# A change to a kernel

A Trainium2 kernel in Tile. Each change is traced through the code before it is run; then its result is given, and at the end why.

## The inputs

From the reference program:

~~~python
kernel_name = 'mk_conv_seq_d2_conv_nchw64_a5f704'
~~~

The reference program's inputs, by name, type and shape:

~~~text
x: float32 [8, 64, 64, 64]
L0_conv_wq: float32 [64, 64]
L0_conv_bq: float32 [64]
L0_conv_wk: float32 [64, 64]
L0_conv_bk: float32 [64]
L0_conv_wv: float32 [64, 64]
L0_conv_bv: float32 [64]
L1_conv_move1: float32 [1, 64, 1, 1]
L1_conv_w1: float32 [64, 64, 1, 1]
L1_conv_cb1: float32 [64]
L1_conv_gamma1: float32 [64]
L1_conv_beta1: float32 [64]
L1_conv_rm1: float32 [64]
L1_conv_rv1: float32 [64]
L1_conv_move3: float32 [1, 64, 1, 1]
L1_conv_w3: float32 [64, 64, 3, 3]
L1_conv_cb3: float32 [64]
L1_conv_gamma3: float32 [64]
L1_conv_beta3: float32 [64]
L1_conv_rm3: float32 [64]
L1_conv_rv3: float32 [64]
L1_conv_move5: float32 [1, 64, 1, 1]
L1_conv_w5: float32 [64, 64, 5, 5]
L1_conv_cb5: float32 [64]
L1_conv_gamma5: float32 [64]
L1_conv_beta5: float32 [64]
L1_conv_rm5: float32 [64]
L1_conv_rv5: float32 [64]
L1_conv_gw: float32 [64, 16]
L1_conv_gb: float32 [64]
~~~

## The kernel

This version passes the check below.

~~~python
from contextlib import ExitStack
import concourse.bass as bass
import concourse.tile as tile
from concourse import mybir
from concourse._compat import with_exitstack
from concourse.masks import make_identity
F32 = mybir.dt.float32
BF16 = mybir.dt.bfloat16
I32 = mybir.dt.int32
AF = mybir.ActivationFunctionType
ALU = mybir.AluOpType
AX = mybir.AxisListType
PSUM = bass.MemoryType.PSUM
P = 128
C = 64
HH = 64
N = HH * HH
KS = (1, 3, 5)
QB = 512
NQ = N // QB
NK = N // P
ROWS = QB // HH
H = C
BN_EPS = 1e-5
TAPS = [[(r, c) for r in range(k) for c in range(k)] for k in KS]
FIRST = [0, 1, 10, 35]
LOW, HIGH = 1e-20, 1e20
@with_exitstack
def conv_seq_kernel(ctx, tc, x, wq, wk, wv, vecs, w1, w3, w5, wtap, gw, out):
    nc = tc.nc
    n_pairs = x.shape[0] * x.shape[1] // P
    xf = x.rearrange("b c h w -> (b c) (h w)")
    of = out.rearrange("b c h w -> (b c) (h w)")
    img = [slice(0, C), slice(C, P)]
    cp = ctx.enter_context(tc.tile_pool(name="const", bufs=1))
    xp = ctx.enter_context(tc.tile_pool(name="xp", bufs=2))
    bp = ctx.enter_context(tc.tile_pool(name="blocks", bufs=10))
    ep = ctx.enter_context(tc.tile_pool(name="ep", bufs=4))
    fp = ctx.enter_context(tc.tile_pool(name="fp", bufs=1))
    sm = ctx.enter_context(tc.tile_pool(name="small", bufs=2))
    ps_s = ctx.enter_context(tc.tile_pool(name="ps_s", bufs=2, space=PSUM))
    ps_a = ctx.enter_context(tc.tile_pool(name="ps_a", bufs=1, space=PSUM))
    ps_m = ctx.enter_context(tc.tile_pool(name="ps_m", bufs=2, space=PSUM))
    def m_tile(name):
        return ps_m.tile([P, QB], F32, tag="m", name=name)
    def load_x(name, rows, queues=(nc.sync,)):
        xt = xp.tile([P, N], F32, tag="x", name=f"x_{name}")
        for c in range(4):
            cols = bass.ts(c, N // 4)
            queues[c % len(queues)].dma_start(out=xt[:, cols], in_=xf[rows, cols])
        return xt
    wq_s = cp.tile([P, P], F32, tag="wq", name="wq_s")
    wk_s = cp.tile([P, P], F32, tag="wk", name="wk_s")
    wv_s = cp.tile([P, P], F32, tag="wv", name="wv_s")
    gw_s = cp.tile([P, P], F32, tag="gw", name="gw_s")
    vec = cp.tile([P, 21], F32, tag="vec", name="vec")
    w_all = xp.tile([P, 35 * C], F32, tag="x", name="w_all")
    nc.scalar.dma_start(out=wq_s, in_=wq)
    nc.sync.dma_start(out=wk_s, in_=wk)
    xt = load_x("0", slice(0, P), (nc.sync, nc.scalar))
    nc.sync.dma_start(out=vec, in_=vecs)
    nc.scalar.dma_start(out=wv_s, in_=wv)
    w_tap = xp.tile([P, FIRST[3], C], F32, tag="v", name="w_tap")
    taps = [slice(0, C), slice(C, 10 * C), slice(10 * C, 35 * C)]
    for n in (2, 1, 0):
        for h in range(2):
            nc.sync.dma_start(
                out=w_all[img[h], taps[n]], in_=(w1, w3, w5)[n].rearrange("o i a b -> o (i a b)")
            )
    for h in range(2):
        nc.sync.dma_start(out=w_tap[img[h]], in_=wtap)
    nc.sync.dma_start(out=gw_s, in_=gw)
    move, cb, gamma = vec[:, 0:3], vec[:, 3:6], vec[:, 6:9]
    beta, rm, rv = vec[:, 9:12], vec[:, 12:15], vec[:, 15:18]
    bq_s, bv_s, gb_s = vec[:, 18:19], vec[:, 19:20], vec[:, 20:21]
    ones = cp.tile([P, P], F32, tag="ones", name="ones")
    nc.vector.memset(ones, 1.0)
    ident = cp.tile([P, P], F32, tag="ident", name="ident")
    make_identity(nc, ident)
    wu = cp.tile([P, P], F32, tag="wu", name="wu")
    nc.gpsimd.memset(wu, 0.0)
    fit = cp.tile([P, 2, n_pairs * (NQ + 1)], F32, tag="fit", name="fit")
    lim = cp.tile([P, 3], F32, tag="lim", name="lim")
    nc.vector.memset(lim[:, 0:1], -LOW)
    nc.vector.memset(lim[:, 1:2], HIGH)
    wt = cp.tile([P, FIRST[3], C], BF16, tag="wt", name="wt")
    pads = [k // 2 for k in KS]
    sy = [[]] + [
        [cp.tile([P, HH + k - 1, HH + k - 1], BF16, tag=f"s{k}{o}", name=f"s{k}{o}") for o in range(2)]
        for k in KS[1:]
    ]
    for t, pad in [(t, pad) for ts, pad in zip(sy, pads) for t in ts]:
        nc.gpsimd.memset(t[:, 0:pad, :], 0.0)
        nc.gpsimd.memset(t[:, HH + pad :, :], 0.0)
        nc.gpsimd.memset(t[:, pad : HH + pad, 0:pad], 0.0)
        nc.gpsimd.memset(t[:, pad : HH + pad, HH + pad :], 0.0)
    mm = cp.tile([P, P], F32, tag="mm", name="mm")
    kb = cp.tile([P, 1], F32, tag="kb", name="kb")
    bv2 = cp.tile([P, 1], F32, tag="bv2", name="bv2")
    ngb = cp.tile([P, 1], F32, tag="ngb", name="ngb")
    inv = cp.tile([P, 3], F32, tag="inv", name="inv")
    def warm(n):
        t = ps_s.tile([P, 2, QB], F32, tag="s", name="warm")[:, 0, :]
        for _ in range(n):
            nc.tensor.matmul(t[:, 0:P], ones, ones, start=True, stop=True)
    def projection():
        t = m_tile("mm_p")
        nc.tensor.matmul(t[:, 0:P], wq_s, wk_s, start=True, stop=True)
        nc.vector.tensor_copy(mm, t[:, 0:P])
    def key_bias():
        t = m_tile("kb_p")
        nc.tensor.matmul(t[:, 0:1], wk_s, bq_s, start=True, stop=True)
        nc.vector.tensor_copy(kb, t[:, 0:1])
    def vectors():
        nc.vector.tensor_scalar(inv, rv, BN_EPS, None, ALU.add)
        nc.vector.tensor_scalar(bv2, bv_s, 2.0, None, ALU.mult)
        nc.vector.tensor_scalar(ngb, gb_s, -1.0, None, ALU.mult)
        nc.scalar.activation(inv, inv, AF.Sqrt)
        nc.scalar.activation(lim[:, 2:3], ones[:, 0:1], AF.Exp)
    sf = cp.tile([P, 3], F32, tag="sf", name="sf")
    nm = cp.tile([P, 3], F32, tag="nm", name="nm")
    def weight_mean(n):
        one = slice(n, n + 1)
        nc.vector.tensor_reduce(nm[:, one], w_all[:, taps[n]], AX.X, ALU.add, negate=True)
        nc.vector.tensor_scalar(nm[:, one], nm[:, one], 1.0 / (C * KS[n] ** 2), None, ALU.mult)
    def weight_scale(n):
        one = slice(n, n + 1)
        nc.vector.tensor_reduce(
            sf[:, one], w_all[:, taps[n]], AX.X, ALU.add, apply_absolute_value=True
        )
        nc.vector.tensor_scalar(sf[:, one], sf[:, one], 1.0 / (C * KS[n] ** 2), None, ALU.mult)
    scale = cp.tile([P, 3], F32, tag="scale", name="scale")
    sh3 = cp.tile([P, 3], F32, tag="sh3", name="sh3")
    shift = cp.tile([P, 1], F32, tag="shift", name="shift")
    def norms():
        nc.vector.reciprocal(inv, inv)
        nc.vector.tensor_tensor(inv, inv, gamma, ALU.mult)
        nc.vector.tensor_tensor(scale, inv, sf, ALU.mult)
        nc.vector.tensor_tensor(sh3, cb, rm, ALU.subtract)
        nc.vector.tensor_tensor(sh3, sh3, inv, ALU.mult)
        nc.vector.tensor_tensor(sh3, sh3, beta, ALU.add)
        nc.vector.tensor_reduce(shift, sh3, AX.X, ALU.add)
    diag = cp.tile([C, 3, C], F32, tag="diag", name="diag")
    nmb = cp.tile([P, 3, C], F32, tag="nmb", name="nmb")
    def mean_rows():
        for n in range(3):
            nc.vector.tensor_scalar(diag[:, n, :], ident[0:C, 0:C], nm[0:C, n : n + 1], None, ALU.mult)
    def mean_rows_out():
        pm = m_tile("nmb_p")
        nc.tensor.matmul(
            pm[:, 0 : 3 * C], ones[0:C, :], diag.rearrange("p n c -> p (n c)"), start=True, stop=True
        )
        nc.vector.tensor_copy(nmb, pm[:, 0 : 3 * C].rearrange("p (n c) -> p n c", c=C))
    def centre(n):
        ws = w_tap[:, FIRST[n] : FIRST[n + 1], :]
        nc.vector.tensor_tensor(
            ws, ws, nmb[:, n : n + 1, :].broadcast_to([P, len(TAPS[n]), C]), ALU.add
        )
    def weight_signs(n):
        nc.scalar.activation(
            wt[:, FIRST[n] : FIRST[n + 1], :], w_tap[:, FIRST[n] : FIRST[n + 1], :], AF.Sign
        )
    class Pair:
        def __init__(self, name, xt):
            self.name, self.x = name, xt
            self.xs = sm.tile([P, 8], F32, tag="xs", name=f"xs_{name}")
            self.q, self.x2, self.s, self.y1, self.acc = {}, {}, {}, {}, {}
            self.es, self.r, self.joint = {}, {}, None
        def tile(self, pool, tag, i, shape=(P, QB), dtype=F32):
            return pool.tile(list(shape), dtype, tag=tag, name=f"{tag}_{self.name}_{i}")
        def mean_part(self, c, cols, scalar=False):
            if scalar:
                junk = ep.tile([P, N // 4], F32, tag="e", name=f"mean_{self.name}_{c}")
                nc.scalar.activation(
                    junk[:, 0 : cols.stop - cols.start],
                    self.x[:, cols],
                    AF.Identity,
                    accum_out=self.xs[:, c : c + 1],
                )
            else:
                nc.vector.tensor_reduce(self.xs[:, c : c + 1], self.x[:, cols], AX.X, ALU.add)
        def mean_scores(self, parts=4):
            xm = self.tile(sm, "xm", 0, (P, 1))
            nc.vector.tensor_reduce(xm, self.xs[:, 0:parts], AX.X, ALU.add)
            self.pm = m_tile(f"pm_{self.name}")
            nc.tensor.matmul(self.pm[:, 0:1], mm, xm, start=True, stop=True)
        def mean_scores_out(self):
            self.mx = self.tile(sm, "mx", 0, (P, 1))
            nc.vector.tensor_scalar(self.mx, self.pm[:, 0:1], 1.0 / N, None, ALU.mult)
            self.nmx = self.tile(sm, "nmx", 0, (P, 1))
            nc.vector.tensor_scalar(self.nmx, self.pm[:, 0:1], -1.0 / N, None, ALU.mult)
        def value_weights(self):
            self.v = self.tile(xp, "v", 0, (P, NK, P))
            wx = self.wx = self.tile(sm, "wx", 0, (P, C + 1))
            for b in range(2):
                nc.vector.tensor_copy(wx[img[b], 0:C], wv_s[img[b], img[b]])
            nc.vector.tensor_tensor(wx[:, C : C + 1], self.mx, kb, ALU.add)
        def values(self, g, unary=True):
            pv = ps_s.tile([P, 2, QB], F32, tag="s", name=f"pv_{self.name}_{g}")
            w = C + 1
            for i in range(4):
                for h in range(2):
                    for b in range(2):
                        nc.tensor.matmul(
                            pv[img[h], b, i * w : (i + 1) * w],
                            self.x[img[b], bass.ds((4 * g + i) * P + h * H, H)],
                            self.wx[img[b], :],
                            start=True,
                            stop=True,
                        )
            pvv = pv[:, :, 0 : 4 * w].rearrange("p b (t c) -> p b t c", c=w)
            nc.scalar.copy(
                self.v[:, 4 * g : 4 * g + 4, :].rearrange("p t (b c) -> p b t c", b=2),
                pvv[:, :, :, 0:C],
            )
            if unary:
                if g == 0:
                    self.eu = self.tile(sm, "eu", 0, (P, 2, NK))
                nc.scalar.activation(
                    self.eu[:, :, 4 * g : 4 * g + 4], pvv[:, :, :, C], AF.Exp
                )
        def unary_part(self, g):
            t = self.tile(sm, "cl", g)
            tv = t.rearrange("p (t b c) -> p b t c", b=2, c=C)
            nc.vector.tensor_tensor(
                tv,
                self.v[:, 4 * g : 4 * g + 4, :].rearrange("p t (b c) -> p b t c", b=2),
                self.eu[:, :, 4 * g : 4 * g + 4].unsqueeze(3).broadcast_to([P, 2, 4, C]),
                ALU.mult,
            )
            if g == 0:
                self.vu = t
            else:
                if g == 1:
                    old, self.vu = self.vu, self.tile(fp, "vu", 0)
                else:
                    old = self.vu
                nc.vector.tensor_tensor(self.vu, old, t, ALU.add)
        def unary_sum(self):
            su = self.tile(sm, "su2", 0, (P, 2))
            nc.vector.tensor_reduce(su, self.eu, AX.X, ALU.add)
            self.eub = self.tile(sm, "cl", "s")[:, 0:P]
            for b in range(2):
                nc.vector.tensor_scalar(self.eub[:, img[b]], ones[:, 0:C], su[:, b : b + 1], None, ALU.mult)
        def unary_end(self):
            po = self.po = m_tile(f"po_{self.name}")
            for t in range(4):
                nc.tensor.matmul(
                    po[:, 0:1], self.vu[:, bass.ts(t, P)], ones[:, 0:1], start=(t == 0), stop=(t == 3)
                )
            nc.tensor.matmul(po[:, 1:2], self.eub, ones[:, 0:1], start=True, stop=True)
        def unary_out(self):
            su = self.tile(sm, "su", 0, (P, 1))
            nc.vector.reciprocal(su, self.po[:, 1:2])
            self.check(su, n_pairs * NQ + int(self.name))
            self.ou = self.tile(sm, "ou", 0, (P, 1))
            nc.vector.scalar_tensor_tensor(self.ou, self.po[:, 0:1], su, bv2, ALU.mult, ALU.add)
        def shifted_unary(self):
            u = self.tile(sm, "u", 0, (P, 1))
            nc.vector.tensor_tensor(u, self.mx, kb, ALU.add)
            for b in range(2):
                nc.vector.tensor_scalar(wu[img[b], img[b]], ones[img[b], 0:C], u[img[b]], None, ALU.mult)
            us = self.tile(sm, "us", 0, (P, NQ))
            ux = self.tile(sm, "ux", 0, (P, NQ))
            um = self.tile(sm, "um", 0, (P, NQ))
            def logits(nb, again):
                pu = m_tile(f"pu_{self.name}_{nb}_{again}")
                nc.tensor.matmul(pu, wu, self.x[:, bass.ts(nb, QB)], start=True, stop=True)
                return pu
            for nb in range(NQ):
                nc.vector.tensor_reduce(um[:, nb : nb + 1], logits(nb, 0), AX.X, ALU.max)
            top = self.tile(sm, "top", 0, (P, 1))
            nc.vector.tensor_reduce(top, um, AX.X, ALU.max, negate=True)
            for nb in range(NQ):
                one = slice(nb, nb + 1)
                eu = self.tile(sm, "cl", f"e{nb}")
                nc.scalar.activation(eu, logits(nb, 1), AF.Exp, bias=top, accum_out=us[:, one])
                nc.vector.scalar_tensor_tensor(
                    eu, eu, 1.0, self.x[:, bass.ts(nb, QB)], ALU.mult, ALU.mult, accum_out=ux[:, one]
                )
            su = self.tile(sm, "su", 1, (P, 1))
            xu = self.tile(sm, "xu", 0, (P, 1))
            nc.vector.tensor_reduce(su, us, AX.X, ALU.add)
            nc.vector.tensor_reduce(xu, ux, AX.X, ALU.add)
            nc.vector.reciprocal(su, su)
            nc.vector.tensor_tensor(xu, xu, su, ALU.mult)
            po = m_tile(f"pw_{self.name}")
            nc.tensor.matmul(po[:, 0:1], wv_s, xu, start=True, stop=True)
            self.ou = self.tile(sm, "ou", 0, (P, 1))
            nc.vector.tensor_tensor(self.ou, po[:, 0:1], bv2, ALU.add)
        def check(self, r, i, sides=(0, 1)):
            w = r.shape[-1]
            for side in sides:
                junk = self.tile(sm, "ck", f"{i}_{side}", dtype=BF16)
                nc.scalar.activation(
                    junk[:, 0:w],
                    r,
                    AF.Sign,
                    bias=lim[:, side : side + 1],
                    scale=1.0 - 2.0 * side,
                    accum_out=fit[:, side, i : i + 1],
                )
        def query_tiles(self, qb, two=None):
            self.pq = (two or misc_banks)(f"pq_{self.name}_{qb}")
        def queries(self, qb, b):
            nc.tensor.matmul(
                self.pq[b][img[b], :],
                mm[img[b], img[b]],
                self.x[img[b], bass.ts(qb, QB)],
                start=True,
                stop=True,
            )
        def queries_out(self, qb):
            q = self.q[qb] = self.tile(sm, "q", qb)
            nc.vector.tensor_scalar(q[img[0]], self.pq[0][img[0]], self.mx[img[0]], None, ALU.subtract)
            nc.scalar.activation(q[img[1]], self.pq[1][img[1]], AF.Identity, bias=self.nmx[img[1]])
        def scores(self, qb, j, neg=None):
            ps = ps_s.tile([P, 2, QB], F32, tag="s", name=f"ps_{self.name}_{qb}_{j}")
            for h in range(2):
                for b in range(2):
                    nc.tensor.matmul(
                        ps[img[h], b, :],
                        self.x[img[b], bass.ds(j * P + h * H, H)],
                        self.q[qb][img[b], :],
                        start=True,
                        stop=neg is None,
                    )
            if neg is not None:
                for b in range(2):
                    nc.tensor.matmul(ps[:, b, :], ones[img[b], :], neg[img[b], :], start=False, stop=True)
            e = ep.tile([P, 2, QB], F32, tag="e", name=f"e_{self.name}_{qb}_{j}")
            nc.scalar.activation(e, ps, AF.Exp, scale=1.0 / 8.0)
            return e
        def weighted(self, qb, j, e):
            if j == 0:
                self.acc[qb] = ps_a.tile([P, 2, QB], F32, tag="acc", name=f"acc_{self.name}_{qb}")
            for b in range(2):
                for h in range(2):
                    nc.tensor.matmul(
                        self.acc[qb][img[b], h, :],
                        self.v[img[h], j, img[b]],
                        e[img[h], b, :],
                        start=(j == 0),
                        stop=(j == NK - 1),
                    )
        def summed(self, qb, j, e):
            if j == 0:
                self.first = e
            elif j == 1:
                self.es[qb] = self.tile(sm, "es", qb, (P, 2, QB))
                nc.vector.tensor_tensor(self.es[qb], self.first, e, ALU.add)
            else:
                nc.vector.tensor_tensor(self.es[qb], self.es[qb], e, ALU.add)
        def weighted_out(self, qb, parts=(slice(0, QB),)):
            acc = self.acc[qb]
            self.acc[qb] = self.tile(fp, "o", qb, (P, 2, QB))
            for c in parts:
                nc.scalar.copy(self.acc[qb][:, :, c], acc[:, :, c])
        def sums(self, qb):
            self.sums_p = m_tile(f"su_{self.name}_{qb}")
            es = self.es.pop(qb)
            for b in range(2):
                for h in range(2):
                    i = 2 * b + h
                    nc.tensor.matmul(
                        self.sums_p[32 * i : 32 * i + 32, 0 : QB // 2],
                        ones[:, 0:32],
                        es[:, b, bass.ts(h, QB // 2)],
                        start=True,
                        stop=True,
                        tile_position=(0, 32 * i),
                    )
        def reciprocals(self, qb, part):
            if part == 0:
                self.rc = self.tile(fp, "rc", qb, (P, QB // 2))
            c = bass.ts(part, P)
            nc.vector.reciprocal(self.rc[:, c], self.sums_p[:, c])
        def spread(self, qb):
            self.r[qb] = self.tile(fp, "r", qb)
            for b in range(2):
                for s in range(2):
                    for h in range(2):
                        i, o = C * b + 32 * h, C * b + 32 * s
                        nc.sync.dma_start(
                            out=self.r[qb][o : o + 32, bass.ts(h, QB // 2)], in_=self.rc[i : i + 32, :]
                        )
        def sums_wide(self, qb):
            self.sums_p = m_tile(f"su_{self.name}_{qb}")
            es = self.es.pop(qb)
            for b in range(2):
                nc.tensor.matmul(self.sums_p[img[b], :], ones[:, 0:C], es[:, b, :], start=True, stop=True)
        def reciprocals_wide(self, qb, cols):
            if cols.start == 0:
                self.r[qb] = self.tile(fp, "r", qb)
            for a in range(cols.start, cols.stop, P):
                c = slice(a, min(a + P, cols.stop))
                nc.vector.reciprocal(self.r[qb][:, c], self.sums_p[:, c])
        def added(self, qb, cols=slice(0, QB)):
            if cols.start == 0:
                self.x2[qb] = self.tile(bp, "x2", qb)
            acc = self.acc[qb]
            nc.vector.tensor_tensor(self.x2[qb][:, cols], acc[:, 0, cols], acc[:, 1, cols], ALU.add)
        def finish(self, qb, cols=slice(0, QB)):
            x2 = self.x2[qb][:, cols]
            nc.vector.tensor_tensor(x2, x2, self.r[qb][:, cols], ALU.mult)
            nc.vector.scalar_tensor_tensor(
                x2, x2, self.ou, self.x[:, bass.ts(qb, QB)][:, cols], ALU.add, ALU.add
            )
        def check_block(self, qb, side):
            self.check(self.rc, int(self.name) * NQ + qb, (side,))
        def join(self):
            y = [self.tile(sm, "cl", f"j{p}", (P, 2 * QB), BF16) for p in (P, C)]
            self.joint = y, self.tile(sm, "es", "j", (P, 2 * QB))
            for i in range(2):
                cols = bass.ts(i, QB)
                self.y1[NQ - 2 + i] = [t[:, cols] for t in y]
                self.s[NQ - 2 + i] = self.joint[1][:, cols]
        def signs(self, qb, r0=0, r1=ROWS):
            if qb not in self.y1:
                self.y1[qb] = [
                    sm.tile([p, QB], BF16, tag=f"y{p}", bufs=4, name=f"y{p}_{self.name}_{qb}")
                    for p in (P, C)
                ]
            y, cols = self.y1[qb], slice(r0 * HH, r1 * HH)
            nc.scalar.activation(y[0][:, cols], self.x2[qb][:, cols], AF.Sign, bias=move[:, 0:1])
            nc.sync.dma_start(out=y[1][img[0], cols], in_=y[0][img[1], cols])
        def signs_wide(self, qb, n, r0=0, r1=ROWS, queues=(nc.sync, nc.sync)):
            pad, w = pads[n], HH + KS[n] - 1
            rows = slice(qb * ROWS + r0 + pad, qb * ROWS + r1 + pad)
            nc.scalar.activation(
                sy[n][0][:, rows, pad : pad + HH],
                self.x2[qb][:, r0 * HH : r1 * HH].rearrange("p (h w) -> p h w", w=HH),
                AF.Sign,
                bias=move[:, n : n + 1],
            )
            for b in range(2):
                queues[b].dma_start(out=sy[n][1][img[1 - b], rows, :], in_=sy[n][0][img[b], rows, :])
        def rows(self, qb):
            return qb * ROWS, ROWS, self.y1[qb], qb
        def joint_rows(self, r0, r1, i):
            y = [t[:, r0 * HH : r1 * HH] for t in self.joint[0]]
            return N // HH - 2 * ROWS + r0, r1 - r0, y, NQ - 2 + i
        def conv_tap(self, rows, z, b, h, n, i, first, last):
            r0, nr, y, _ = rows
            if n == 0:
                data = y[b][img[0], :].rearrange("p (h w) -> p h w", w=HH)
            else:
                r, c = TAPS[n][i]
                data = sy[n][h ^ b][img[h], bass.ds(r0 + r, nr), c : c + HH]
            nc.tensor.matmul(
                z[n][h][img[b], 0 : nr * HH].rearrange("p (h w) -> p h w", w=HH),
                wt[img[h], FIRST[n] + i, :],
                data,
                start=first,
                stop=last,
            )
        def convs_out(self, rows, z, n):
            r0, nr, _, col = rows
            w = nr * HH
            qb, at = divmod(r0 * HH, QB)
            if n == 1:
                if qb not in self.s:
                    self.s[qb] = self.tile(bp, "sb", qb)
                if qb == 0:
                    self.gap = self.tile(sm, "gap", 0, (P, NQ + 1))
            s = self.s[qb]
            if self.joint is not None and qb >= NQ - 2:
                s, at = self.joint[1], at + (qb - NQ + 2) * QB
            s = s[:, at : at + w]
            if n == 1:
                nc.scalar.activation(s, z[1][0][:, 0:w], AF.Identity, bias=shift, scale=scale[:, 1:2])
                return
            for h in range(len(z[n])):
                gap = dict(accum_out=self.gap[:, col : col + 1]) if (n, h) == (2, 1) else {}
                nc.vector.scalar_tensor_tensor(
                    s, z[n][h][:, 0:w], scale[:, n : n + 1], s, ALU.mult, ALU.add, **gap
                )
        def gate_mean(self):
            self.ga = self.tile(sm, "ga", 0, (P, 1))
            some = NQ + (self.joint is not None)
            nc.vector.tensor_reduce(self.ga, self.gap[:, 0:some], AX.X, ALU.add)
        def gate(self):
            pg = m_tile(f"pg_{self.name}")
            nc.tensor.matmul(pg[:, 0:1], gw_s, self.ga, start=True, stop=True)
            self.gt = self.tile(sm, "gt", 0, (P, 1))
            nc.scalar.activation(self.gt, pg[:, 0:1], AF.Exp, bias=ngb, scale=-1.0 / N)
            nc.vector.tensor_scalar(self.gt, self.gt, 1.0, None, ALU.add)
            nc.vector.reciprocal(self.gt, self.gt)
        def store(self, qb, rows, queue=nc.sync):
            s = self.s.pop(qb)
            nc.vector.scalar_tensor_tensor(s, s, self.gt, self.x2.pop(qb), ALU.mult, ALU.add)
            queue.dma_start(out=of[rows, bass.ts(qb, QB)], in_=s)
    def mix(q, c, two1=None, two2=None):
        seqs = {}
        for b in range(2):
            own, copy = [], []
            if q is not None:
                own += ["q", None, None, None]
            if c is not None:
                t1, t3, t5 = [[(n, i) for i in range(KS[n] ** 2)] for n in range(3)]
                half0, half1 = (own, copy) if b == 0 else (copy, own)
                n0 = (35 + len(own)) // 2 - 10 - len(half0)
                early = max(7 - len(half0), 0) if q is not None else 0
                early = min(early, n0)
                half0 += t5[0:early] + t1 + t3 + t5[early:n0]
                half1 += t5[n0:]
            seqs[b, b], seqs[b, 1 - b] = own, copy
        if c is not None:
            p, rows = c
            z, name = {}, f"{p.name}_{rows[0]}"
            ones_ = two1(f"z01_{name}")
            z[0], z[1] = ones_[0:1], ones_[1:2]
        if q is not None:
            q[0].query_tiles(q[1])
        last = {}
        for key, seq in seqs.items():
            for at, t in enumerate(seq):
                if t not in ("q", None):
                    last[key, t[0]] = at
        begun = set()
        for at in range(max(len(seq) for seq in seqs.values())):
            for (b, h), seq in sorted(seqs.items(), key=lambda item: (item[0][0] != item[0][1], item[0])):
                t = seq[at] if at < len(seq) else None
                if t is None:
                    continue
                if t == "q":
                    q[0].queries(q[1], b)
                    continue
                n, i = t
                if n == 2 and n not in z:
                    z[n] = two2(f"z2_{name}")
                p.conv_tap(rows, z, b, h, n, i, (b, h, n) not in begun, at == last[(b, h), n])
                begun.add((b, h, n))
            if q is not None and at == 3:
                q[0].queries_out(q[1])
            if c is not None and at == max(last[(b, 0), 1] for b in range(2)):
                p.convs_out(rows, z, 1)
                p.convs_out(rows, z, 0)
        if c is not None:
            p.convs_out(rows, z, 2)
    def banks(pool, tag):
        def two(name):
            t = pool.tile([P, 2, QB], F32, tag=tag, name=name)
            return [t[:, 0, :], t[:, 1, :]]
        return two
    quarters = [slice(c * N // 4, (c + 1) * N // 4) for c in range(4)]
    acc_banks, score_banks = banks(ps_a, "acc"), banks(ps_s, "s")
    def misc_banks(name):
        return [m_tile(f"{name}_{h}") for h in range(2)]
    def rows_of(pr):
        return slice(pr * P, (pr + 1) * P)
    def attend(pairs):
        pending = None
        n_blocks = n_pairs * NQ
        def block(g):
            return pairs[g // NQ], g % NQ
        def rows(g):
            return pairs[g // NQ], pairs[g // NQ].rows(g % NQ)
        def plan(g):
            at = {}
            def put(i, f, *a):
                at.setdefault(i, []).append((f, a))
            pr, qb = divmod(g, NQ)
            def nx():
                return pairs[pr + 1]
            if g >= 1:
                p, b = block(g - 1)
                put(0, p.weighted_out, b)
            if qb == 3 and pr >= 1:
                put(0, pairs[pr - 1].gate)
            if qb == 4 and pr + 1 < n_pairs:
                put(0, lambda: nx().mean_scores())
                put(0, lambda: nx().mean_scores_out())
                put(1, lambda: nx().value_weights())
            if qb == 0 and pr >= 1 or g == 1:
                put(0, pairs[g // NQ].unary_end)
                put(0, pairs[g // NQ].unary_out)
            if g == 2:
                put(0, mean_rows_out)
            def both():
                q = block(g + 1) if g + 1 < n_blocks else None
                mix(q, rows(g - 3) if g >= 3 else None, acc_banks, score_banks)
            put(0, both)
            if g >= 1:
                put(0, p.sums, b)
                for part in range(2):
                    put(4 + 2 * part, p.reciprocals, b, part)
                put(7, p.spread, b)
                put(8, p.check_block, b, 0)
                put(10, p.check_block, b, 1)
                put(10, p.added, b)
                put(12, p.finish, b)
                put(15, p.signs_wide, b, 2)
                put(17, p.signs_wide, b, 1)
                put(19, p.signs, b)
            if qb == 2 and pr >= 1:
                put(20, pairs[pr - 1].gate_mean)
            if qb == 3 and pr >= 1:
                for i in range(NQ):
                    put(3 + 3 * i, pairs[pr - 1].store, i, rows_of(pr - 1))
            if g == 0:
                for i in range(NQ):
                    put(max(4 * i - 1, 0), pairs[0].values, i)
                    put(4 * i + 1, pairs[0].unary_part, i)
                put(31, pairs[0].unary_sum)
                for i, n in enumerate((2, 1, 0)):
                    put(8 + 8 * i, weight_mean, n)
                    put(12 + 8 * i, weight_scale, n)
            if g == 1:
                put(10, norms)
                put(11, mean_rows)
            if g == 2:
                for n in range(3):
                    put(12 + 5 * n, centre, n)
                    put(14 + 5 * n, weight_signs, n)
            if pr + 1 < n_pairs:
                if qb == 2:
                    def begin():
                        pairs[pr + 1] = Pair(str(pr + 1), load_x(str(pr + 1), rows_of(pr + 1)))
                    put(1, begin)
                if qb == 3:
                    for c in range(4):
                        put(14 + 4 * c, lambda c=c: nx().mean_part(c, quarters[c]))
                if qb >= 4:
                    for h in range(2):
                        i = 2 * (qb - 4) + h
                        put(14 + 8 * h, lambda i=i: nx().values(i))
                        put(17 + 8 * h, lambda i=i: nx().unary_part(i))
                    if qb == NQ - 1:
                        put(28, lambda: nx().unary_sum())
            if g == n_blocks - 1:
                put(1, pairs[-1].join)
                put(22, lambda: mix(None, rows(n_blocks - 3), misc_banks, score_banks))
                put(27, lambda: mix(None, (pairs[-1], pairs[-1].joint_rows(0, 6, 0)), misc_banks, score_banks))
            return at
        for g in range(n_blocks):
            pr, qb = divmod(g, NQ)
            at = plan(g)
            p = pairs[pr]
            for j in range(NK):
                new = (p, qb, j, p.scores(qb, j))
                if pending is not None:
                    pending[0].weighted(*pending[1:])
                    pending[0].summed(*pending[1:])
                for f, a in at.pop(j, ()):
                    f(*a)
                pending = new
            assert not at, at.keys()
        pending[0].weighted(*pending[1:])
        pending[0].summed(*pending[1:])
        p, b = pairs[-1], NQ - 1
        parts = [(0, 5), (5, ROWS)]
        p.weighted_out(b, [slice(r0 * HH, r1 * HH) for r0, r1 in parts])
        p.sums_wide(b)
        warm(26)
        for r0, r1 in parts:
            cols = slice(r0 * HH, r1 * HH)
            p.added(b, cols)
            p.reciprocals_wide(b, cols)
            p.finish(b, cols)
            for n in (2, 1):
                p.signs_wide(b, n, r0, r1, (nc.sync, nc.gpsimd))
            p.signs(b, r0, r1)
        p.check(p.r[b], n_blocks - 1)
        mix(None, (p, p.joint_rows(6, 11, 1)), acc_banks, score_banks)
        mix(None, (p, p.joint_rows(11, 16, 2)), misc_banks, score_banks)
        p.gate_mean()
        p.gate()
        for i in range(NQ):
            p.store(i, rows_of(n_pairs - 1), nc.sync if i % 2 == 0 else nc.scalar)
    with tc.manual_schedule():
        first = Pair("0", xt)
        warm(6)
        projection()
        vectors()
        for c in range(3):
            first.mean_part(c, quarters[c], c == 1)
        for c in range(2):
            first.mean_part(3 + c, slice(N * (6 + c) // 8, N * (7 + c) // 8), c == 1)
        first.query_tiles(0, score_banks)
        for b in range(2):
            first.queries(0, b)
        warm(20)
        first.mean_scores(5)
        first.mean_scores_out()
        first.queries_out(0)
        key_bias()
        first.value_weights()
        attend([first] + [None] * (n_pairs - 1))
    nb_ = sm.tile([P, 1], F32, tag="nb", name="nb")
    nc.vector.tensor_reduce(nb_, fit, AX.XY, ALU.add)
    nc.vector.tensor_scalar(nb_, nb_, n_pairs * (NQ * QB + 2.0) + QB, None, ALU.is_equal)
    pb = m_tile("pb")
    nc.tensor.matmul(pb[:, 0:1], ones, nb_, start=True, stop=True)
    good = sm.tile([P, 1], I32, tag="good", name="good")
    nc.vector.tensor_copy(good, pb[:, 0:1])
    n_good = nc.values_load(good[0:1, 0:1])
    with tc.If(n_good < P):
        neg = sm.tile([P, QB], F32, tag="neg", bufs=1, name="neg")
        nc.vector.memset(neg, 0.0)
        with tc.For_i(0, n_pairs * P, P) as row:
            rows = bass.ds(row, P)
            p = Pair("g", load_x("g", rows))
            for c in range(4):
                p.mean_part(c, quarters[c])
            p.mean_scores()
            p.mean_scores_out()
            p.value_weights()
            p.shifted_unary()
            for g in range(NQ):
                p.values(g, unary=False)
            for qb in range(NQ):
                mix((p, qb), None)
                for h in range(QB // P):
                    part = sm.tile([P, 2, NQ], F32, tag="part", name=f"part_{qb}_{h}")
                    for kb_ in range(NQ):
                        ps = ps_s.tile([P, 2, QB], F32, tag="s", name=f"px_{qb}_{h}_{kb_}")
                        for b in range(2):
                            nc.tensor.matmul(
                                ps[:, b, :],
                                p.q[qb][img[b], bass.ts(h, P)],
                                p.x[img[b], bass.ts(kb_, QB)],
                                start=True,
                                stop=True,
                            )
                        nc.vector.tensor_reduce(part[:, :, kb_], ps, AX.X, ALU.max)
                    nm = sm.tile([P, 2], F32, tag="nmx", name=f"nmx_{qb}_{h}")
                    nc.vector.tensor_reduce(nm, part, AX.X, ALU.max, negate=True)
                    pn = m_tile(f"pn_{qb}_{h}")
                    for b in range(2):
                        nc.tensor.matmul(
                            pn[C * b : C * b + 1, 0:P], nm[:, b : b + 1], ident, start=True, stop=True
                        )
                        nc.vector.tensor_copy(
                            neg[C * b : C * b + 1, bass.ts(h, P)], pn[C * b : C * b + 1, 0:P]
                        )
                for j in range(NK):
                    e = p.scores(qb, j, neg)
                    p.weighted(qb, j, e)
                    p.summed(qb, j, e)
                p.weighted_out(qb)
                p.sums_wide(qb)
                p.reciprocals_wide(qb, slice(0, QB))
                p.added(qb)
                p.finish(qb)
            for qb in range(NQ):
                for n in (1, 2):
                    p.signs_wide(qb, n)
            for qb in range(NQ):
                p.signs(qb)
                mix(None, (p, p.rows(qb)), acc_banks, score_banks)
            p.gate_mean()
            p.gate()
            for qb in range(NQ):
                p.store(qb, rows)
def kernel(**inputs):
    import numpy as np
    import concourse.bacc as bacc
    from concourse.bass_utils import run_bass_kernel_spmd
    def twice(w):
        a, b = w.shape
        z = np.zeros((2 * a, 2 * b), w.dtype)
        z[:a, :b] = w
        z[a:, b:] = w
        return z
    def conv(name):
        return np.asarray(inputs["L1_conv_" + name])
    lin = {n: np.asarray(inputs["L0_conv_" + n]) for n in ("wq", "wk", "wv", "bq", "bv")}
    groups = 4
    cg = C // groups
    order = np.arange(C).reshape(cg, groups).T.reshape(C)
    gw, gb = conv("gw"), conv("gb")
    gate_w = np.zeros((C, C), gw.dtype)
    for new, old in enumerate(order):
        g = old // cg
        gate_w[g * cg : (g + 1) * cg, new] = gw[old]
    cols = [conv(f"{n}{k}").reshape(C) for n in ("move", "cb", "gamma", "beta", "rm", "rv") for k in KS]
    cols += [lin["bq"], lin["bv"], gb[order]]
    vecs = np.stack(cols, axis=1)
    wtap = np.concatenate(
        [conv(f"w{k}").transpose(1, 2, 3, 0).reshape(C, k * k, C) for k in KS], axis=1
    )
    arrays = {
        "x": np.asarray(inputs["x"]),
        "wq": twice(lin["wq"]),
        "wk": twice(lin["wk"]),
        "wv": twice(lin["wv"].T),
        "vecs": np.concatenate([vecs, vecs], axis=0),
        "w1": conv("w1"),
        "w3": conv("w3"),
        "w5": conv("w5"),
        "wtap": wtap,
        "gw": twice(gate_w),
    }
    arrays = {f"in_{n}": np.ascontiguousarray(a) for n, a in arrays.items()}
    nc = bacc.Bacc("TRN2", target_bir_lowering=False, num_devices=1)
    args = [
        nc.dram_tensor(n, a.shape, mybir.dt.from_np(a.dtype), kind="ExternalInput").ap()
        for n, a in arrays.items()
    ]
    res = nc.dram_tensor("out", arrays["in_x"].shape, F32, kind="ExternalOutput").ap()
    with tile.TileContext(nc) as tc:
        conv_seq_kernel(tc, *args, res)
    r = run_bass_kernel_spmd(nc, [arrays], core_ids=[0])
    return r.results[0]["out"]
~~~

## The check

Each version is built for the chip and then run in the instruction-level simulator with its race detector on. The run must end, and the outputs must be finite and agree with the reference within bounds. A version can fail by a data race, a semaphore race, a deadlock, NaN or inf, wrong values, a read of memory that it has not written, or a refusal by the build. The simulator fills memory that was never written with NaN and refuses most reads of bytes that still belong to an earlier tile. Tile gives a tile its slot at its first write; tiles of one tag take their slots in the order in which the code first writes them, while other ready work may be reordered; a deadlock over slots is found when the kernel is built. The race detector takes semaphore waits and drains, with what follows from them, as order. Queue order serves between TensorE's matmuls and transposes, except in the row-tile case below; on another engine it does not order a compute instruction's write after an earlier compute instruction's read, whatever the distance. It also counts as data races, when nothing orders them, two engines on one PSUM bank and 32-partition quadrant, reads included; two matmuls from different row tiles of one tiling mode into one bank and quadrant; and two Pool instructions in which different Q7 cores both read or both write the same 16 partitions, the cores being counted from each operand's start partition. A wait on an engine's compute instruction covers its earlier compute instructions. Most reads of SBUF or PSUM bytes last written under another tensor's name are refused, padding included.

## Change 1, to the kernel above

~~~diff
--- before.py
+++ after.py
@@ -57,8 +57,8 @@
     w_all = xp.tile([P, 35 * C], F32, tag="x", name="w_all")
     nc.scalar.dma_start(out=wq_s, in_=wq)
     nc.sync.dma_start(out=wk_s, in_=wk)
+    nc.scalar.dma_start(out=vec, in_=vecs)
     xt = load_x("0", slice(0, P), (nc.sync, nc.scalar))
-    nc.sync.dma_start(out=vec, in_=vecs)
     nc.scalar.dma_start(out=wv_s, in_=wv)
     w_tap = xp.tile([P, FIRST[3], C], F32, tag="v", name="w_tap")
     taps = [slice(0, C), slice(C, 10 * C), slice(10 * C, 35 * C)]
@@ -458,7 +458,7 @@
             r0, nr, _, col = rows
             w = nr * HH
             qb, at = divmod(r0 * HH, QB)
-            if n == 1:
+            if n == 0:
                 if qb not in self.s:
                     self.s[qb] = self.tile(bp, "sb", qb)
                 if qb == 0:
@@ -467,8 +467,8 @@
             if self.joint is not None and qb >= NQ - 2:
                 s, at = self.joint[1], at + (qb - NQ + 2) * QB
             s = s[:, at : at + w]
-            if n == 1:
-                nc.scalar.activation(s, z[1][0][:, 0:w], AF.Identity, bias=shift, scale=scale[:, 1:2])
+            if n == 0:
+                nc.scalar.activation(s, z[0][0][:, 0:w], AF.Identity, bias=shift, scale=scale[:, 0:1])
                 return
             for h in range(len(z[n])):
                 gap = dict(accum_out=self.gap[:, col : col + 1]) if (n, h) == (2, 1) else {}
@@ -490,7 +490,7 @@
             s = self.s.pop(qb)
             nc.vector.scalar_tensor_tensor(s, s, self.gt, self.x2.pop(qb), ALU.mult, ALU.add)
             queue.dma_start(out=of[rows, bass.ts(qb, QB)], in_=s)
-    def mix(q, c, two1=None, two2=None):
+    def mix(q, c, one=None, two=None):
         seqs = {}
         for b in range(2):
             own, copy = [], []
@@ -502,14 +502,12 @@
                 n0 = (35 + len(own)) // 2 - 10 - len(half0)
                 early = max(7 - len(half0), 0) if q is not None else 0
                 early = min(early, n0)
-                half0 += t5[0:early] + t1 + t3 + t5[early:n0]
+                half0 += t5[0:early] + t3[0:3] + t1 + t3[3:] + t5[early:n0]
                 half1 += t5[n0:]
             seqs[b, b], seqs[b, 1 - b] = own, copy
         if c is not None:
             p, rows = c
             z, name = {}, f"{p.name}_{rows[0]}"
-            ones_ = two1(f"z01_{name}")
-            z[0], z[1] = ones_[0:1], ones_[1:2]
         if q is not None:
             q[0].query_tiles(q[1])
         last = {}
@@ -527,17 +525,19 @@
                     q[0].queries(q[1], b)
                     continue
                 n, i = t
-                if n == 2 and n not in z:
-                    z[n] = two2(f"z2_{name}")
+                if n not in z:
+                    z[n] = (one_bank, one, two)[n](f"z{n}_{name}")[0 : max(n, 1)]
                 p.conv_tap(rows, z, b, h, n, i, (b, h, n) not in begun, at == last[(b, h), n])
                 begun.add((b, h, n))
             if q is not None and at == 3:
                 q[0].queries_out(q[1])
-            if c is not None and at == max(last[(b, 0), 1] for b in range(2)):
-                p.convs_out(rows, z, 1)
-                p.convs_out(rows, z, 0)
+            for n in range(2):
+                if c is not None and at == max(last[(b, 0), n] for b in range(2)):
+                    p.convs_out(rows, z, n)
         if c is not None:
             p.convs_out(rows, z, 2)
+    def one_bank(name):
+        return [m_tile(name)]
     def banks(pool, tag):
         def two(name):
             t = pool.tile([P, 2, QB], F32, tag=tag, name=name)
@@ -630,8 +630,8 @@
                         put(28, lambda: nx().unary_sum())
             if g == n_blocks - 1:
                 put(1, pairs[-1].join)
-                put(22, lambda: mix(None, rows(n_blocks - 3), misc_banks, score_banks))
-                put(27, lambda: mix(None, (pairs[-1], pairs[-1].joint_rows(0, 6, 0)), misc_banks, score_banks))
+                put(22, lambda: mix(None, rows(n_blocks - 3), one_bank, score_banks))
+                put(27, lambda: mix(None, (pairs[-1], pairs[-1].joint_rows(0, 6, 0)), one_bank, score_banks))
             return at
         for g in range(n_blocks):
             pr, qb = divmod(g, NQ)
@@ -662,8 +662,8 @@
                 p.signs_wide(b, n, r0, r1, (nc.sync, nc.gpsimd))
             p.signs(b, r0, r1)
         p.check(p.r[b], n_blocks - 1)
-        mix(None, (p, p.joint_rows(6, 11, 1)), acc_banks, score_banks)
-        mix(None, (p, p.joint_rows(11, 16, 2)), misc_banks, score_banks)
+        mix(None, (p, p.joint_rows(6, 11, 1)), one_bank, score_banks)
+        mix(None, (p, p.joint_rows(11, 16, 2)), acc_banks, score_banks)
         p.gate_mean()
         p.gate()
         for i in range(NQ):
@@ -672,9 +672,10 @@
         first = Pair("0", xt)
         warm(6)
         projection()
+        first.mean_part(0, quarters[0])
         vectors()
-        for c in range(3):
-            first.mean_part(c, quarters[c], c == 1)
+        first.mean_part(1, quarters[1], True)
+        first.mean_part(2, quarters[2])
         for c in range(2):
             first.mean_part(3 + c, slice(N * (6 + c) // 8, N * (7 + c) // 8), c == 1)
         first.query_tiles(0, score_banks)
~~~

### Trace

1. The hunks in order.
- Hunk 1: the `vec` load moves to the `nc.scalar` queue, ahead of `load_x("0", ...)`.
- Hunks 2 and 3: in `convs_out`, the allocation of `self.s[qb]` (tag "sb") and `self.gap`, and the initialising activation, move from `n == 1` to `n == 0`, reading `z[0][0]` and `scale[:, 0:1]`.
- Hunk 4: parameters renamed `one`, `two`.
- Hunk 5: `t3[0:3]` goes ahead of `t1`; the shared `z01` tile is removed.
- Hunk 6: `z[0]` comes from `one_bank` (tag "m", `ps_m`, bufs=2), `z[1]` from `one(...)[0:1]`, `z[2]` from `two(...)[0:2]`; `convs_out` runs for n=0 and n=1 at separate positions.
- Hunks 7 and 8: the tail calls swap `misc_banks` and `acc_banks` for `one_bank` and `acc_banks`.
- Hunk 9: `mean_part(0)` moves ahead of `vectors()`.

2. Hunks 1 and 9. `vec` is one DMA into one tile, and Tile orders its readers (`vectors()` and `key_bias` among them) after it on either queue. `mean_part(0, quarters[0])` reads `xt` and writes `xs[:, 0:1]`; it needs nothing from `vectors()`. Columns 0 to 4 of `xs` are still all written before `mean_scores(5)`.

3. Sequences with q and c both set. For b=0, `own` holds 4 entries, `half0` is `own`, n0 = 39//2 − 10 − 4 = 5, early = 3. Sequence (0,0): q at 0, gaps 1–3, t5 at 4–6, t3[0:3] at 7–9, t1 at 10, t3[3:] at 11–16, t5[3:5] at 17–18. For b=1, `half0` is `copy`, n0 = 9, early = 7. Sequence (1,0): t5 at 0–6, t3 at 7–9, t1 at 10, t3 at 11–16, t5 at 17–18. So `convs_out(0)` is at 10, `convs_out(1)` at 16, `convs_out(2)` after the loop.

With q None: n0 = 17 − 10 = 7, early = 0; t3 at 0–2, t1 at 3, t3 at 4–9, t5 at 10–16 for both b. `convs_out(0)` is at 3 and `convs_out(1)` at 9.

4. Is `s` written before it is read? n=0 comes first in both cases and writes `s = z0*scale0 + shift`; n=1 adds one bank (`len(z[1])` is 1); n=2 adds two, with `accum_out` into `gap` at (2,1). The sum equals the old one up to rounding order. `gap` is allocated at n=0 with `qb == 0`, once per pair, since n=0 occurs once per `mix`. The joint calls start at rows 48, 54 and 59, giving qb 6, 6, 7, which `join` has already put in `self.s`. The activation reads fp32 PSUM on ScalarE with pointer scale and bias, which is legal.

5. Accumulation flags. The Trainium skill, page "PSUM — Partial Sum Buffer", states that a first matmul clears the written-bits of the whole bank on the quadrants it writes, so two groups open at once in one bank and quadrant cannot both use `first_mm`: the second one's start makes the first lose its partial sum. The t1 matmul now falls inside the t3 group. Do they share a bank? `z[0]` is an "m" tile, and `z[1]` is bank 0 of an "acc" tile or another "m" tile; these are separate live tiles. Inside `z[1][0]`, b=0 writes partitions 0–63 and b=1 partitions 64–127, disjoint quadrants. `start` is keyed on `(b, h, n)` in `begun`, unchanged. All n=0 and n=1 taps have h=0 and read `wt[img[0]]`, one row tile, so no cross-row-tile write enters those banks.

6. "m" slots in `both()`, middle trip g=5, j=0. Code order: `weighted_out`, `mix`, `sums`. `pq_0` and `pq_1` are written at position 0 and take both slots. Their readers are in `queries_out` at 3. `z0` is first written at 10 and waits for the release of a `pq` slot; the VectorE subtract and the ScalarE Identity that free them depend on matmuls at position 0 and on a "q" slot whose previous owner's scores are already issued. `z0` is read at 10 by the activation. `sums` then takes the other freed slot, and `sums_p` is read at j=4 and 6, long before the next `mix`. No reader sits behind the write that waits for it.

7. Trips with more "m" tiles. At qb=3, `pg` is written and read inside `gate` before `mix`. At qb=4, `pm` is read by `mean_scores_out`; at qb=0 or g=1, `po` by `unary_out`; at g=2, `nmb_p` by its copy. Each is closed before `pq`. For g=0, 1, 2, c is None and no `z` exists. At the last g, q is None: `z0` and `sums_p` need two slots, and both are free.

8. The "acc" slot (bufs=1). `weighted(g−1, 31)` ends the old accumulator, `weighted_out` copies it, `z1` is first written at 7, read by `convs_out(1)` at 16 on VectorE, and the new accumulator is written at j=1. The VectorE reader needs `s` from the activation at 10, earlier in code. Bank 1 of this tile is now never written. Is it read? `[0 : max(n, 1)]` keeps only `t[:, 0, :]`, so nothing touches it.

9. Tail at j=22 and 27 of the last block. The accumulator is live, so both come from "m": `z1` at position 0, `z0` at 3. `sums_p` was released at j=6. At j=27, `z1` waits on a slot from j=22, whose readers were issued at positions 3 and 9 of that call. Two tiles, two slots.

10. After the loop. `sums_wide` holds one "m" slot until `reciprocals_wide` of the second part, which precedes the first `mix` in code. In `joint_rows(6, 11, 1)`, `z1` takes the free slot and `z0` takes the slot of `sums_p` once those reciprocals finish; they depend on `sums_wide` and on nothing in this `mix`. In `joint_rows(11, 16, 2)`, `z1` takes "acc", released by `weighted_out`, and `z0` takes an "m" slot freed in the preceding call. `pg` follows with a slot whose readers are already issued. Only columns 0:320 are written, and `convs_out` reads `0:w` with w = 320.

11. The "s" slots (bufs=2). With q set, `z2` is first written at position 0 by (1,0), as before. With q None, `half1` starts with t5[7:] at position 0, unchanged. The other slot holds the scores of step j, freed by the Exp already issued.

12. The fallback under `tc.If`. `mix((p, qb), None)` makes no `z`. `mix(None, ..., acc_banks, score_banks)` takes one "m", one "acc" and one "s" tile, each read inside the call. No pool gains a tag or a buffer, so PSUM stays at 4 + 2 + 2 = 8 banks.

13. Bank collisions between engines. `z0` is read by ScalarE alone, after both of its matmuls; `z1` and `z2` by VectorE alone, after their last taps. The reuse of a `pq` or `sums_p` slot follows the release that waits on all its readers.

14. Weighing. No fault was found in the printed lines. The riskiest new access is the first write of `z0` into an "m" slot while `pq_0` and `pq_1` have filled the pool; `if q is not None and at == 3: q[0].queries_out(q[1])` closes it, seven positions before t1 at 10. The second is the slot of `sums_p` in step 10, closed by `p.reciprocals_wide(b, cols)` preceding the `mix`. The forecast is a pass.

Verdict before the run: it passes the check (chance of passing: 88 in 100).

### Result

The version passed the check. It also gave the right result on a Trainium2 chip.

## Why change 1 passed

A near version read memory that it had not written, or went out of bounds:

~~~text
RuntimeError: Attempt to read data for psum tensor z1_0_0_1741 (id: 128) accessed memory that's potentially conflicting with
  - acc_0_2_1291 (line 336, id: 93)
~~~

From that version to this one:

~~~diff
--- before.py
+++ after.py
@@ -527,5 +527,5 @@
                 n, i = t
                 if n not in z:
-                    z[n] = (one_bank, one, two)[n](f"z{n}_{name}")
+                    z[n] = (one_bank, one, two)[n](f"z{n}_{name}")[0 : max(n, 1)]
                 p.conv_tap(rows, z, b, h, n, i, (b, h, n) not in begun, at == last[(b, h), n])
                 begun.add((b, h, n))
~~~

The weak place is the new lazy allocation of `z[1]`. In `both()`, in the last tail call and in the fallback, `one` is `acc_banks`, which returns two banks, `[t[:, 0, :], t[:, 1, :]]`. All `t3` taps go into `half0`, so n=1 has only h=0 and writes only `z[1][0]`. Since n=1 no longer returns early from `convs_out`, it now enters `for h in range(len(z[n]))`, which reads every bank in the list. The slice `[0 : max(n, 1)]` cuts `z[1]` to one bank, so the loop reads only what was written.

The near version lacks the slice, so `len(z[1])` is 2 and VectorE reads `z[1][1]`. The message names `z1_0_0`, the tile of pair 0, row 0, made at g=3, against `acc_0_2`, the previous owner of the single "acc" slot, whose bank 1 bytes are still there. The deciding rule is the check's refusal of bytes that belong to an earlier tile; the loop bound comes from the code. On a chip (not run) that read would likely add the old accumulator half, times `scale[:, 1:2]`, into `s`. In the kernel before the change, n=1 read `z[1][0]` alone and `z[1]` was `ones_[1:2]`, one bank.

The trace in hindsight. The forecast was right. Step 8 decided it: it asked whether the unwritten bank 1 of the "acc" tile is read and closed it with `[0 : max(n, 1)]`; step 4 added that `len(z[1])` is 1. Step 11 is false in one detail: with q set, the sorted order at position 0 is (0,0), (1,1), (0,1), (1,0), so `z2` is first written by (0,1), whose `half1` starts with `t5[5]`, and not by (1,0). The position, 0, is right and the outcome does not change. Step 14 ranked the "m" slot pressure as the riskiest access, while the near version shows the unwritten bank to be the place that breaks. The build and the pass settle the slot questions of steps 6, 9 and 10.

To carry over. When a change alters which helper allocates a list of PSUM banks and a consumer loops over `len` of that list, check that every bank in the list has a matmul writing it under the new tile's name, for each helper that a caller passes in.
